# A change to a kernel

A Trainium2 kernel in Tile for eight cores. Each change is traced through the code before it is run; then its result is given, and at the end why.

## The inputs

The reference program's inputs, by name, type and shape, before any split over the cores:

~~~text
x: bfloat16 [4, 512, 32, 32]
L0_conv_w_q: bfloat16 [512, 512]
L0_conv_w_k: bfloat16 [512, 512]
L0_conv_w_v: bfloat16 [512, 512]
L0_conv_w_head: bfloat16 [8, 8]
L0_conv_in_gamma: bfloat16 [8]
L0_conv_in_beta: bfloat16 [8]
L0_conv_w_proj: bfloat16 [512, 512]
L0_conv_b_proj: bfloat16 [512]
L1_conv_q_params: bfloat16 [2, 9]
L1_conv_fc_w: bfloat16 [512, 9]
L1_conv_fc_b: bfloat16 [512]
L2_conv_Wq: bfloat16 [512, 512]
L2_conv_bq: bfloat16 [512]
L2_conv_Wkv: bfloat16 [1024, 512]
L2_conv_bkv: bfloat16 [1024]
L2_conv_Wp: bfloat16 [512, 512]
L2_conv_bp: bfloat16 [512]
L3_conv_mempool: bfloat16 [2048, 512]
~~~

## The kernel

This version passes the check below. Parts that the changes do not touch are left out, as marked.

~~~python
import ml_dtypes
import numpy as np
import concourse.bass as bass
import concourse.tile as tile
from concourse import mybir
from concourse.libnrt import (
    PhysicalAddress,
    get_dma_mask_from_physical,
    logical_to_physical_core_id,
)
from contextlib import ExitStack
BF = mybir.dt.bfloat16
F32 = mybir.dt.float32
ALU = mybir.AluOpType
ACTF = mybir.ActivationFunctionType
AX = mybir.AxisListType
GROUPS = [list(range(8))]
NM = 1
GOOD = 8 * 128 * 544
def input_shard_spec():
    return {
        "x": (("core_a", "core_b"), None, None, None),
    }
LO_R, HI_R = 1e-4, 1e13
SQ_SHIFT = 2.0**-25
def _bits(v, n):
    return [(v >> (n - 1 - i)) & 1 for i in range(n)]
def _invgray(g, n):
    b, acc = 0, 0
    for i in range(n - 1, -1, -1):
        acc ^= (g >> i) & 1
        b |= acc << i
    return b
def _consts():
    P = 128
    cols = {}
    parts = []
    def put(name, a):
        a = np.asarray(a, np.float32).reshape(P, -1)
        off = sum(x.shape[1] for x in parts)
        cols[name] = (off, a.shape[1])
        parts.append(a)
# ... lines 43 to 55 left out
    selv = np.zeros((P, P), np.float32)
    for gp in range(4):
        for g2 in range(2):
# ... lines 59 to 70 left out
    def putb(name, a):
        a = np.asarray(a, np.float32).reshape(P, -1)
        off = sum(x.shape[1] for x in bfparts)
        bfcols[name] = (off, a.shape[1])
        bfparts.append(a)
    putb("ident", np.eye(P))
    sg = np.ones((P, 4, 10), np.float32)
# ... lines 78 to 81 left out
    sel = np.zeros((P, P), np.float32)
# ... lines 83 to 94 left out
    for gp in range(4):
        for g2 in range(2):
# ... lines 97 to 99 left out
def kernel(tc, ins, outs):
    nc = tc.nc
    out = outs[0]
    V, S, G, T, SY = nc.vector, nc.scalar, nc.gpsimd, nc.tensor, nc.sync
# ... lines 104 to 107 left out
    with es:
# ... lines 109 to 111 left out
        cb = pp.tile([128, ba.shape[1]], BF, name="cb")
        cf = pp.tile([128, fa.shape[1]], F32, name="cf")
        def C(name):
            o, n = fcols[name]
            return cf[:, o : o + n]
        def CB(name):
            o, n = bcols[name]
            return cb[:, o : o + n]
        ident = CB("ident")
        mem = pp.tile([128, 16, 512], BF, name="mem")
        vecT = pp.tile([128, 32], F32, name="vecT")
        fcT = pp.tile([16, 512], BF, name="fcT")
        W1 = pp.tile([128, 3, 128], BF, name="W1")
        A1t = pp.tile([128, 4, 4], F32, name="A1t")
        A2t = pp.tile([128, 4, 4], F32, name="A2t")
        Mx = pp.tile([128, 2, 4, 4], F32, name="Mx")
        mxt = pp.tile([128, 4], F32, name="mxt")
        eps5 = pp.tile([128, 1], F32, name="eps5")
        V.memset(eps5[:], 1e-5)
        epsv = pp.tile([128, 1], F32, name="epsv")
        V.memset(epsv[:], 1e-5 - 1.0 / (1024.0 * 1024.0))
        onesb = pp.tile([128, 128], BF, name="onesb")
        V.memset(onesb[:], 1.0)
        scw = pp.tile([128, 8, 4], F32, name="scw")
        Wm = pp.tile([128, 4, 2, 16], BF, name="Wm")
        gam = pp.tile([128, 4], F32, name="gam")
        gmf = pp.tile([128, 2, 8], F32, name="gmf")
        whb = pp.tile([128, 8, 8], BF, name="whb")
        gmb = pp.tile([128, 2, 8], BF, name="gmb")
        qpb = pp.tile([128, 18], BF, name="qpb")
        vecs = pp.tile([32, 128], BF, name="vecs")
        fcn = pp.tile([128, 4, 9], BF, name="fcn")
        Kt = pp.tile([128, 2, 4, 512], BF, name="Kt")
        Vb = pp.tile([128, 2, 8, 4, 128], BF, name="Vb")
        alr = [pp.tile([128, 4], F32, name=f"alr{i}") for i in range(NM)]
        K2 = pp.tile([128, 2, 4, 512], BF, name="K2")
        V2 = pp.tile([128, 2, 4, 8, 65], BF, name="V2")
        st1r = [pp.tile([128, 8], F32, name=f"st1r{i}") for i in range(NM)]
        st3r = [pp.tile([128, 8], F32, name=f"st3r{i}") for i in range(NM)]
        rv = [nc.dram_tensor(f"rv{i}", [4, 4, 4, 128, 2, 2, 64], BF) for i in range(NM)]
        flg = pp.tile([128, 16], F32, name="flg")
        flr = pp.tile([128, 8, 16], F32, name="flr")
# ... lines 154 to 159 left out
        nvec = off
        def vcol(nm, k, n=1):
            return vecT[:, voff[nm] + k : voff[nm] + k + n]
        xv = ins["x"][0].rearrange("(k p) h w -> p k (h w)", p=128)
        def small_loads():
            V.memset(vecs[:], 0.0)
            for nm, o in voff.items():
                n = ins[nm].shape[0] // 128
                G.dma_start(out=vecs[o : o + n, :], in_=ins[nm][:].rearrange("(k p) -> k p", p=128))
            G.dma_start(out=whb[:], in_=ins["L0_conv_w_head"][:, :].partition_broadcast(128))
            G.dma_start(out=gmb[:, 0, :], in_=ins["L0_conv_in_gamma"][:].partition_broadcast(128))
            G.dma_start(out=gmb[:, 1, :], in_=ins["L0_conv_in_beta"][:].partition_broadcast(128))
            G.dma_start(out=fcn[:], in_=ins["L1_conv_fc_w"][:, :].rearrange("(k p) q -> p k q", p=128))
        cce = None
        shared = [Kt[:], Vb[:], K2[:], V2[:], flr[:]] + [t[:] for t in st1r + st3r + alr] + [r[:, :, :, :, :, :, :] for r in rv]
        cc = es.enter_context(tc.collective(replica_groups=GROUPS, shared_outs=shared, sems=18 * NM + 1))
        def pair_send(dst, src, sem):
            for arm in tc.SwitchCoreId([mybir.EngineType.Pool], n=128):
                r = arm.logical % 8
                base = arm.logical - r
                me = arm.pa.phys
                peer = logical_to_physical_core_id(base + (r ^ 1), arm.node_id_4, trn_type="TRN2")
                pa = PhysicalAddress.from_phys(peer)
                d = dst(r) if callable(dst) else dst
                s_ = src(r) if callable(src) else src
                cc.remote_dma(d, s_, remote_sem=sem, pid=pa.pnc, routing_id=pa.rid, dma_engine_mask=get_dma_mask_from_physical(me, peer) & 0xFFFF)
        def whole(mode):
            safe = mode == 1
            sems = list(cc.sems[18 * mode : 18 * mode + 18])
            with tc.sbuf_pool(name=f"pf{mode}", bufs=1) as pf, ExitStack() as pes:
                _whole(safe, mode, sems, pf, pes)
        def _whole(safe, mode, sems, pf, pes):
# ... lines 192 to 196 left out
            def ps_sc(dt=F32):
                n = 512 if dt == F32 else 1024
                return psb[0].tile([128, 2, n], dt, name="sc", tag="sc", bufs=2)
            def ps_m(shape=(128, 512), dt=F32):
                if psb:
                    return psb[0].tile(list(shape), dt, name="pm", tag="pm", bufs=2)
                return psa.tile(list(shape), dt, name="pm", tag="pm", bufs=5)
            def ps_ot():
                return psa.tile([128, 512], F32, name="oT", tag="oT", bufs=2)
            def ps_po():
                return psb[0].tile([128, 2, 512], F32, name="po", tag="po", bufs=1)
            def small(shape, dt=F32, name="sm"):
                return pf.tile(shape, dt, name=name, tag=name, bufs=2)
            def raw(nk=4):
                return pf.tile([128, 4, 512], BF, name="raw", tag="raw", bufs=4)
            def wt():
                return pf.tile([128, 4, 512], BF, name="wT", tag="wT", bufs=6)
            def etile():
                return pf.tile([128, 1024], BF, name="E", tag="E", bufs=8)
            x = pf.tile([128, 4, 2, 512], BF, name="x", tag="x")
# ... lines 217 to 221 left out
            def load_w(ap, eng, nk=4):
                t = raw()
                eng.dma_start(out=t[:, 0:nk], in_=ap.rearrange("(k p) c -> p k c", p=128))
                return t
# ... lines 226 to 231 left out
            wpd = pf.tile([128, 4, 8, 2, 64], BF, name="wpd", tag="x1f")
# ... lines 233 to 251 left out
            grs_ins = []
            def group_rstd(st, gname):
                pg = ps_m((128, 2, 4))
                T.matmul(pg[:], lhsT=C(gname), rhs=st, start=True, stop=True)
                g = small([128, 2, 4], name="gst")
                V.tensor_copy(g[:], pg[:])
                var = small([128, 4], name="gvar")
                V.scalar_tensor_tensor(var[:], g[:, 0, :], -1.0, g[:, 0, :], ALU.mult, ALU.mult)
                V.tensor_tensor(var[:], g[:, 1, :], var[:], ALU.add)
                ln = small([128, 4], name="glnt")
                S.activation(ln[:], var[:], ACTF.Ln, bias=eps5[:])
                r = small([128, 4], name="grs")
                grs_ins.append(S.activation(r[:], ln[:], ACTF.Exp, scale=-0.5))
                return g, r
# ... lines 266 to 268 left out
            xcd = pf.tile([128, 4, 64, 16], BF, name="xcd", tag="xn")
# ... lines 270 to 282 left out
            def evac(dst, src):
                cp_i[0] += 1
                if cp_i[0] % 2:
                    V.tensor_copy(dst, src)
                else:
                    last_copy[0] = S.copy(dst, src)
            def transp(dst, w, nko, psfn, ev=evac):
                for kc in range(4):
                    pt = psfn((128, nko, 128), BF)
                    for ko in range(nko):
                        T.transpose(pt[:, ko, :], w[:, ko, kc * 128 : kc * 128 + 128], ident)
                    ev(dst[:, kc, : nko * 128], pt[:].rearrange("p a b -> p (a b)"))
            def transp_one(dst, w, kc, psfn, ev):
                pt = psfn((128, 4, 128), BF)
                for ko in range(4):
                    T.transpose(pt[:, ko, :], w[:, ko, kc * 128 : kc * 128 + 128], ident)
                ev(dst[:, kc, :], pt[:].rearrange("p a b -> p (a b)"))
            wkT, wqT, wvT = wt(), wt(), wt()
            wpj2 = pf.tile([128, 8, 512], BF, name="wpj2", tag="wpj2")
            Qo = pf.tile([128, 4, 8, 64], BF, name="Qo")
# ... lines 303 to 308 left out
            def kbd(l, o):
                for hh_ in range(2):
                    rows = slice(hh_ * 64, hh_ * 64 + 64)
                    dst = Kb[l][o // 2][rows, (o % 2) * 2 : (o % 2) * 2 + 2, :].rearrange("p a b -> p (a b)").rearrange("p (c s t) -> p c s t", s=2, t=16)
                    (V if l == 0 else G).tensor_copy(dst[:, :, hh_, :], Kt[rows, l, o, :].rearrange("p (c t) -> p c t", t=16))
# ... lines 314 to 326 left out
            if mode == 0:
# ... lines 328 to 335 left out
                with tc.issue_after(xni.ins):
                    whv = whb[:].rearrange("p g (k s) -> p g k s", s=2)
                    sct = pp.tile([128, 8, 4], F32, name="sct")
                    V.tensor_scalar(sct[:], whv[:, :, :, 0], C("half")[:, 0:1], None, ALU.mult)
                    V.scalar_tensor_tensor(scw[:], whv[:, :, :, 1], C("half")[:, 1:2], sct[:], ALU.mult, ALU.add)
                    wh1 = pp.tile([128, 8, 8], F32, name="wh1")
                    V.tensor_tensor(wh1[:], whb[:], C("hsel").unsqueeze(1).to_broadcast([128, 8, 8]), ALU.mult)
                    wh2 = pp.tile([128, 8], F32, name="wh2")
# ... lines 344 to 348 left out
                    gt = pp.tile([128, 4], F32, name="gt")
# ... lines 350 to 374 left out
            rhv = pf.tile([64, 8], BF, name="rhv")
# ... lines 376 to 380 left out
            bia = pf.tile([128, 4, 8], F32, name="bia")
            V.tensor_tensor(bia[:], pcv[:], gmf[:, 1, :].unsqueeze(1).to_broadcast([128, 4, 8]), ALU.mult)
            V.tensor_tensor(bia[:], bia[:], vcol("L0_conv_b_proj", 0, 4).unsqueeze(2).to_broadcast([128, 4, 8]), ALU.add)
            xb = pf.tile([128, 4, 512], F32, name="xb", tag="xb")
            cc.wait_inc(sK, 16, acquire=[Kt[:]])
            if not safe:
                Kb[1] = [wt(), wt()]
# ... lines 388 to 404 left out
            sx = pf.tile([128, 4, 512], F32, name="sx", tag="x1f")
            st1 = pf.tile([128, 2, 4], F32, name="st1")
            s1 = pf.tile([128, 2, 4, 2], F32, name="s1")
            V.memset(s1[:, 1, :, 1:2], 0.0)
            rall = pf.tile([128, 32], F32, name="rall")
            stt_ = psa.tile([128, 512], F32, name="stt", tag="stt", bufs=1)
# ... lines 411 to 432 left out
            stc = pf.tile([128, 512], F32, name="stc")
            rcb = pf.tile([128, 512], BF, name="rcb")
            ss = pf.tile([128, 2], F32, name="ss")
            ssd = pf.tile([128, 4], F32, name="ssd")
            ob0 = pf.tile([128, 4, 512], F32, name="ob0")
            def half_norm(h, outp, bank):
                hs = slice(h * 256, h * 256 + 256)
                lns = pf.tile([128, 256], F32, name="lns", tag="lns")
                S.activation(lns[:], stp[:, hs], ACTF.Ln)
                S.activation(rcb[:, hs], lns[:], ACTF.Exp, scale=-1.0)
                pbq = bank()
                T.matmul(pbq[:, 0:256], lhsT=CB("selq"), rhs=rcb[:, hs], start=True, stop=True)
                r2t = pf.tile([128, 512], F32, name="r2t", tag="r2t")
                S.activation(r2t[:, 0:256], pbq[:, 0:256], ACTF.Square)
                S.copy(stc[:, hs], stp[:, hs])
                V.scalar_tensor_tensor(r2t[:, 256:512], stp[:, hs], 1.0, r2t[:, 0:256], ALU.mult, ALU.mult, accum_out=ss[:, h : h + 1])
                if h == 0:
                    V.tensor_scalar(ssd[:], C("gmask"), ss[:, 0:1], None, ALU.mult)
                else:
                    V.scalar_tensor_tensor(ssd[:], C("gmask"), ss[:, 1:2], ssd[:], ALU.mult, ALU.add)
                for p in range(2):
                    pb = bank()
                    for g2 in range(2):
                        gp = 2 * p + g2
                        T.matmul(pb[:, g2 * 256 : g2 * 256 + 256], lhsT=CB("selb")[:, gp * 128 : gp * 128 + 128], rhs=rcb[:, hs], start=True, stop=True)
                    if safe:
                        rbs = pf.tile([128, 512], F32, name="rbs", tag="E", bufs=8)[:]
                    else:
                        rbs = sx[:, 2 + p, :]
                    S.copy(rbs, pb)
                    V.tensor_tensor(ob0[:, 2 * p : 2 * p + 2, hs], outp(h, p), rbs.rearrange("p (a b) -> p a b", a=2), ALU.mult)
            cc_v = [False]
            def vwait():
                if not cc_v[0]:
                    cc_v[0] = True
                    cc.wait_inc(sV, 16, acquire=[Vb[:, 1]])
            if safe:
                vwait()
                for gp in range(4):
                    eqs = [wt() for _ in range(4)]
                    pog = ps_ot()
                    for s_ in range(2):
                        g = 2 * gp + s_
                        Qg = pf.tile([128, 4, 1024], BF, name="Qg", tag="Qg", bufs=2)
# ... lines 477 to 512 left out
            else:
                bank = lambda: ps_m()[:]
                oTs, rws, Es, sqs = {}, {}, {}, {}
                def raw_scores(D, n):
                    if n == 0:
                        rws[D] = pf.tile([128, 8, 256], BF, name="rw", tag="Qg", bufs=2)
# ... lines 519 to 545 left out
                def stats(D, n):
                    h, d = D // 8, D % 8
                    src = Es if n == 0 else sqs
                    for j in range(2):
                        for gp in range(4):
                            T.matmul(stt_[32 * gp : 32 * gp + 32, h * 256 : h * 256 + 256], lhsT=CB("ind")[:, 32 * n : 32 * n + 32], rhs=src[D, j][:, gp * 256 : gp * 256 + 256], start=(d == 0 and j == 0 and n == 0), stop=(d == 7 and j == 1 and n == 1))
                def pv(D):
                    h, d = D // 8, D % 8
                    if d == 0:
                        oTs[h] = [ps_ot(), ps_ot()]
                    for j in range(2):
                        b = 2 * d + j
                        for gp in range(4):
                            T.matmul(oTs[h][gp // 2][:, (gp % 2) * 256 : (gp % 2) * 256 + 256], lhsT=Vb[:, b // 8, b % 8, gp, :], rhs=Es[D, j][:, gp * 256 : gp * 256 + 256], start=(b == 0 and gp % 2 == 0), stop=(b == 15 and gp % 2 == 1))
# ... lines 560 to 578 left out
                half_norm(1, lambda h, p: oTs[1][p][:].rearrange("p (a b) -> p a b", a=2), bank)
            pal = ps_m((128, 16))
            T.matmul(pal[:, 0:4], lhsT=C("selv"), rhs=ssd[:], start=True, stop=True)
            als = small([128, 4], name="als")
            V.tensor_copy(als[:], pal[:, 0:4])
            pair_send(alr[mode][:], als[:], sA)
            cc.wait_inc(sA, 16, acquire=[alr[mode][:]])
            al = small([128, 4], name="al")
            V.tensor_tensor(al[:], als[:], alr[mode][:], ALU.add)
            lnv = small([128, 4], name="lnv")
            S.activation(lnv[:], al[:], ACTF.Ln, bias=epsv[:])
            S.activation(al[:], lnv[:], ACTF.Exp, scale=-0.5)
            V.tensor_tensor(al[:], al[:], gam[:], ALU.mult)
            obw = wt()
            x1f = pf.tile([128, 4, 512], F32, name="x1f", tag="x1f")
            for gp in range(4):
                if gp % 2 == 0:
                    V.tensor_scalar(obw[:, gp, :], ob0[:, gp, :], al[:, gp : gp + 1], None, ALU.mult)
                else:
                    S.activation(obw[:, gp, :], ob0[:, gp, :], ACTF.Copy, scale=al[:, gp : gp + 1])
            pjs = []
            for o in range(4):
                if o % 2 == 0:
                    pjs.append([ps_m(), ps_m()])
                cs_ = slice((o % 2) * 256, (o % 2) * 256 + 256)
                for j in range(8):
                    for s_ in range(2):
                        rows = slice(s_ * 64, s_ * 64 + 64)
                        T.matmul(pjs[-1][s_][:, cs_], lhsT=wpj2[rows, j, o * 128 : o * 128 + 128], rhs=obw[rows, :, j * 64 : j * 64 + 64], start=(j == 0), stop=(j == 7))
                for s_ in range(2):
                    V.scalar_tensor_tensor(
                        x1f[:, o, :].rearrange("p (a s t) -> p s a t", s=2, t=64)[:, s_],
                        pjs[-1][s_][:, cs_].rearrange("p (a t) -> p a t", t=64),
                        1.0,
                        xb[:, o, :].rearrange("p (a s t) -> p s a t", s=2, t=64)[:, s_],
                        ALU.mult, ALU.add, accum_out=s1[:, 0, o, s_ : s_ + 1],
                    )
                jk = etile()
                S.activation(jk[:, 0:512], x1f[:, o, :], ACTF.Square, accum_out=s1[:, 1, o, 0:1])
            V.reduce_sum(st1[:].rearrange("p a b -> p (a b)"), s1[:].rearrange("p a b c -> p (a b) c"), axis=AX.X)
            st1f = st1[:].rearrange("p a b -> p (a b)")
            pair_send(st1r[mode][:], st1f, s1s)
            cc.wait_inc(s1s, 16, acquire=[st1r[mode][:]])
            sc_ = pf.tile([128, 2, 4], F32, name="sc_")
            scf = sc_[:].rearrange("p a b -> p (a b)")
            V.tensor_tensor(scf, st1f, st1r[mode][:], ALU.add)
            g1, r1 = group_rstd(scf, "gms")
            ri1 = small([128, 4], name="ri1v")
            V.reciprocal(ri1[:], r1[:])
            mean = small([128, 4], name="mean")
            V.tensor_scalar(mean[:], sc_[:, 0, :], 1.0 / 1024.0, None, ALU.mult)
            yc = small([128, 4], name="yc")
            V.tensor_tensor(yc[:], mean[:], g1[:, 0, :], ALU.subtract)
            yv = small([128, 4], BF, name="yv")
            V.tensor_tensor(yv[:], yc[:], r1[:], ALU.mult)
            pu = ps_m((128, 16))
            T.matmul(pu[:, 0:4], lhsT=W1[:, 0, :], rhs=yv[:], start=True, stop=True)
            vmx = small([128, 8, 4], name="vmx")
            V.tensor_tensor(vmx[:], Mx[:].rearrange("p a b c -> p (a b) c"), pu[:, 0:4].unsqueeze(1).to_broadcast([128, 8, 4]), ALU.mult)
            vsx = small([128, 2, 4], BF, name="vsx")
            with nc.allow_low_precision("bf16 matmul operand"):
                V.reduce_sum(vsx[:].rearrange("p a b -> p (a b)"), vmx[:], axis=AX.X)
            pph = ps_m((128, 16))
            for s_ in range(2):
                T.matmul(pph[:, 0:4], lhsT=W1[:, 1 + s_, :], rhs=vsx[:, s_, :], start=(s_ == 0), stop=(s_ == 1))
            prb = small([128, 4], BF, name="prb")
            S.activation(prb[:], pph[:, 0:4], ACTF.Square)
            pz = ps_m((16, 16))
            for k in range(4):
                T.matmul(pz[0:10, 0:1], lhsT=CB("sg")[:, k * 10 : k * 10 + 10], rhs=prb[:, k : k + 1], start=(k == 0), stop=(k == 3))
            zb = small([16, 1], BF, name="zb")
            V.tensor_copy(zb[0:10, :], pz[0:10, 0:1])
            plg = ps_m((128, 16))
            T.matmul(plg[:, 4:5], lhsT=CB("sel")[0:10, :], rhs=zb[0:10, :], start=True, stop=True)
            for k in range(4):
                T.matmul(plg[:, k : k + 1], lhsT=fcT[0:10, k * 128 : k * 128 + 128], rhs=zb[0:10, :], start=True, stop=True)
            nr = small([128, 1], name="nr")
            V.reciprocal(nr[:], plg[:, 4:5])
            lg = small([128, 4], name="lg")
            V.scalar_tensor_tensor(lg[:], plg[:, 0:4], nr[:], vcol("L1_conv_fc_b", 0, 4), ALU.mult, ALU.add)
            ex = small([128, 4], name="ex")
            S.activation(ex[:], lg[:], ACTF.Exp, scale=-1.0)
            A1 = small([128, 4], name="A1")
            B1 = small([128, 4], name="B1")
            er = small([128, 4], name="er")
            V.scalar_tensor_tensor(ex[:], ex[:], 1.0, ri1[:], ALU.add, ALU.mult)
            V.reciprocal(er[:], ex[:])
            V.tensor_scalar(A1[:], er[:], 1.0, None, ALU.add)
            V.scalar_tensor_tensor(B1[:], g1[:, 0, :], -1.0, er[:], ALU.mult, ALU.mult)
            var = small([128, 4], name="cvar")
            V.scalar_tensor_tensor(var[:], mean[:], -1.0, mean[:], ALU.mult, ALU.mult)
            V.scalar_tensor_tensor(var[:], sc_[:, 1, :], 1.0 / 1024.0, var[:], ALU.mult, ALU.add)
            st2 = small([128, 2, 4], name="st2")
            tmp4 = small([128, 4], name="tmp4")
            V.tensor_tensor(tmp4[:], er[:], yc[:], ALU.mult)
            V.tensor_tensor(st2[:, 0, :], tmp4[:], mean[:], ALU.add)
            av = small([128, 4], name="av")
            V.tensor_tensor(av[:], A1[:], var[:], ALU.mult)
            V.tensor_tensor(av[:], av[:], A1[:], ALU.mult)
            V.tensor_tensor(st2[:, 1, :], st2[:, 0, :], st2[:, 0, :], ALU.mult)
            V.tensor_tensor(st2[:, 1, :], st2[:, 1, :], av[:], ALU.add)
            g2, r2_ = group_rstd(st2[:].rearrange("p a b -> p (a b)"), "gm")
            A2 = small([128, 4], name="A2")
            B2 = small([128, 4], name="B2")
            V.tensor_tensor(B2[:], B1[:], g2[:, 0, :], ALU.subtract)
            V.tensor_tensor(A2[:], A1[:], r2_[:], ALU.mult)
            V.tensor_tensor(B2[:], B2[:], r2_[:], ALU.mult)
            if mode == 0:
                okl = pf.tile([128, 512], F32, name="okl", tag="E", bufs=8)
                V.tensor_scalar(okl[:], stc[:], C("rng")[:, 1:2], None, ALU.is_le)
                okm = pf.tile([128, 512], F32, name="okm", tag="E", bufs=8)
                V.scalar_tensor_tensor(okm[:], stc[:], C("rng")[:, 0:1], okl[:], ALU.is_ge, ALU.mult, accum_out=flg[:, 0:1])
            def ps_sct(shape, dt):
                return psb[0].tile(list(shape), dt, name="sct_", tag="sc", bufs=2) if psb else psa.tile(list(shape), dt, name="oT", tag="oT", bufs=2)
            w2qT, w2kT, w2vT, w2pT = wt(), wt(), wt(), wt()
            for dstw, srcw in ((w2kT, w2k_n), (w2qT, w2q_n), (w2vT, w2v_n), (w2pT, w2p_n)):
                transp(dstw, srcw, 4, ps_sct, S.copy)
            memT = [pf.tile([128, 4, 1024], BF, name="memT", tag=tg) for tg in ("x", "xn")]
            def mem_tr(it, ev=S.copy):
                pt = ps_sct((128, 4, 128), BF)
                for kc in range(4):
                    T.transpose(pt[:, kc, :], mem[:, it, kc * 128 : kc * 128 + 128], ident)
                ev(memT[it // 8][:, :, (it % 8) * 128 : (it % 8) * 128 + 128], pt[:])
            for it in range(10):
                mem_tr(it)
# ... lines 704 to 713 left out
            def k2(o):
                pk = ps_m()
                for k in range(4):
                    T.matmul(pk[:], lhsT=w2kT[:, k, o * 128 : o * 128 + 128], rhs=hT[:, k, :], start=(k == 0), stop=(k == 3))
                V.tensor_scalar(K2[:, 0, o, :], pk[:], vcol("L2_conv_bkv", o), None, ALU.add)
            def k2send(part):
                a, b, sem = ((0, 1, sK2), (1, 4, sK2b))[part]
                pair_send(K2[:, 1, a:b].rearrange("p a b -> p (a b)"), K2[:, 0, a:b].rearrange("p a b -> p (a b)"), sem)
            def q2(o):
                pq = ps_m()
                for k in range(4):
                    T.matmul(pq[:], lhsT=w2qT[:, k, o * 128 : o * 128 + 128], rhs=hT[:, k, :], start=(k == 0), stop=(k == 3))
                V.tensor_scalar(Q2[:, o, :], pq[:], vcol("L2_conv_bq", o), 0.125, ALU.add, ALU.mult)
            def vproj(t):
                pq = ps_m()
                for k in range(4):
                    T.matmul(pq[:], lhsT=hT[:, k, t * 128 : t * 128 + 128], rhs=w2vT[:, k, :], start=(k == 0), stop=(k == 3))
                V.tensor_copy(V2[:, 0, t, :, 0:64], pq[:].rearrange("p (h d) -> p h d", d=64))
# ... lines 732 to 750 left out
            def proj_early(ph):
                pqs.append(ps_sc())
                for o in (2 * ph, 2 * ph + 1):
                    for c in range(3):
                        T.matmul(pqs[ph][:, o % 2, :], lhsT=w2pT[:, c, o * 128 : o * 128 + 128], rhs=oT2[:, c, :], start=(c == 0), stop=False)
            def v2(t, h):
                return V2[:, t // 4, t % 4, h, :]
            def k2wait(part):
                a, b, sem = ((0, 1, sK2), (1, 4, sK2b))[part]
                cc.wait_inc(sem, 16, acquire=[K2[:, 1, a:b]])
            def v2send():
                pair_send(V2[:, 1].rearrange("p a b c -> p (a b c)"), V2[:, 0].rearrange("p a b c -> p (a b c)"), sV2)
            def v2wait():
                cc.wait_inc(sV2, 16, acquire=[V2[:, 1]])
            def gpsimd_x2():
                for k in range(4):
                    G.tensor_scalar(x2f[:, k, :], x1f[:, k, :], A1[:, k : k + 1], B1[:, k : k + 1], ALU.mult, ALU.add)
# ... lines 768 to 793 left out
            else:
                E2 = {}
                pos2 = {}
                def pv2(i):
                    o, t = i // 8, i % 8
                    if t == 0:
                        pos2[o] = ps_po()
                    if t == 4 and o == 0:
                        v2wait()
                    po = pos2[o]
                    for s_ in range(2):
                        for qb in range(4):
                            T.matmul(
                                po[:, s_, qb * 65 : qb * 65 + 65],
                                lhsT=E2[i][:, s_ * 512 + qb * 128 : s_ * 512 + qb * 128 + 128],
                                rhs=v2(t, 2 * o + s_),
                                start=(t == 0 and qb == 0),
                                stop=(t == 7 and qb == 3),
                            )
                    if t == 7:
                        if o == 3:
                            proj_early(0)
                        l2_epilogue(o, po)
                LAG = 5
# ... lines 818 to 843 left out
            x3f = pf.tile([128, 4, 512], F32, name="x3f", tag="xb")
            st3 = pf.tile([128, 2, 4], F32, name="st3")
# ... lines 846 to 855 left out
            if mode == 0:
# ... lines 857 to 860 left out
                cc.remote_dma_broadcast_einops(flr[:], flg[:], remote_sem=cc.sems[18 * NM], repeat="R p f -> S p R f")
            cc.wait_inc(s3s, 16, acquire=[st3r[mode][:]])
            for it in range(10, 16):
                mem_tr(it, S.copy if it % 2 else V.tensor_copy)
# ... lines 865 to 870 left out
            PT = [raw() for _ in range(4)]
            ob3 = pf.tile([128, 4, 4, 128], BF, name="ob3")
            outd = out[:, :, :, :].rearrange("b (k p) h w -> k p b (h w)", p=128)
            att, m16s, m8s, nms, nbs, pas, ees, pms, pts, pqs3 = ({} for _ in range(10))
            def A_(tb, h):
                pas[tb, h] = ps_sc()
                for k in range(4):
                    for j in range(2):
                        T.matmul(pas[tb, h][:, j, :], lhsT=q3[:, k, tb * 128 : tb * 128 + 128], rhs=memT[h][:, k, j * 512 : j * 512 + 512], start=(k == 0), stop=(k == 3))
            def C_(tb, h):
                if h == 0:
                    att[tb] = pf.tile([128, 2, 1024], F32, name="at", tag="wpj2") if tb == 2 else pf.tile([128, 2, 1024], F32, name="at", tag="Qg", bufs=2)
                S.copy(att[tb][:, h, :], pas[tb, h][:].rearrange("p a b -> p (a b)"))
            def X_(tb, h):
                if h == 0:
                    m16s[tb] = small([128, 16], name="m16")
                V.max(m16s[tb][:, h * 8 : h * 8 + 8], att[tb][:, h, :])
            def K_(tb):
                m8s[tb] = small([128, 8], name="m8")
                V.max(m8s[tb][:], m16s[tb][:])
                nms[tb] = small([128, 1], name="nm")
                V.tensor_scalar(nms[tb][:], m8s[tb][:, 0:1], -1.0, None, ALU.mult)
            def E_(tb):
                sm = small([128, 1], name="smm")
                e8 = small([128, 8], name="e8")
                S.activation(e8[:], m8s[tb][:], ACTF.Exp, bias=nms[tb][:], accum_out=sm[:])
                ls = small([128, 1], name="ls")
                S.activation(ls[:], sm[:], ACTF.Ln)
                nbs[tb] = small([128, 1], name="nb")
                V.tensor_tensor(nbs[tb][:], nms[tb][:], ls[:], ALU.subtract)
                ees[tb] = wt()[:].rearrange("p a b -> p (a b)")
                pms[tb] = wt()[:].rearrange("p a b -> p (a b)")
            def EX_(tb, h):
                S.activation(ees[tb][:, h * 1024 : h * 1024 + 1024], att[tb][:, h, :], ACTF.Exp, bias=nbs[tb][:])
            def M_(tb, h):
                hs = slice(h * 1024, h * 1024 + 1024)
                V.scalar_tensor_tensor(pms[tb][:, hs], att[tb][:, h, :], m8s[tb][:, 7:8], ees[tb][:, hs], ALU.is_ge, ALU.mult)
            def P_(tb, i8):
                pts[tb, i8] = ps_m((128, 8, 128), BF)
                for i in range(8):
                    it = i8 * 8 + i
                    T.transpose(pts[tb, i8][:, i, :], pms[tb][:, it * 128 : it * 128 + 128], ident)
            def V_(tb, i8, ev):
                for i4 in (2 * i8, 2 * i8 + 1):
                    ev(PT[i4][:, :, tb * 128 : tb * 128 + 128], pts[tb, i8][:, (i4 % 2) * 4 : (i4 % 2) * 4 + 4, :])
            def F_(tb, c):
                if c == 0:
                    pqs3[tb] = ps_sc()
                for it in range(16):
                    T.matmul(pqs3[tb][:, c // 2, (c % 2) * 128 : (c % 2) * 128 + 128], lhsT=mem[:, it, c * 128 : c * 128 + 128], rhs=PT[it // 4][:, it % 4, tb * 128 : tb * 128 + 128], start=(it == 0), stop=(it == 15))
# ... lines 921 to 938 left out
            def store(tb, c0, n):
                sem = sO[tb] if tb < 3 else sO[3 + c0]
                for arm in tc.SwitchCoreId([mybir.EngineType.Pool, mybir.EngineType.SP], n=128):
                    if arm.logical % 8 == 0:
                        cc.wait_inc(sem, 64, acquire=[rv[mode][tb, c0 : c0 + n]])
                        for c in range(c0, c0 + n):
                            SY.dma_start(
                                out=outd[c][:, :, tb * 256 : tb * 256 + 256],
                                in_=rv[mode][tb, c].rearrange("b p g h t -> p b (g h t)"),
                            )
            with tc.manual_schedule(engines={mybir.EngineType.PE, mybir.EngineType.DVE, mybir.EngineType.Activation}):
                def ACX(tb, h):
                    A_(tb, h)
                    C_(tb, h)
                    X_(tb, h)
                def EM(tb, h):
                    EX_(tb, h)
                    M_(tb, h)
# ... lines 957 to 1017 left out
        hh = pp.tile([128, 18], F32, name="hh")
        ki = pp.tile([128, 18], mybir.dt.int32, name="ki")
        kf = pp.tile([128, 18], F32, name="kf")
        ab = pp.tile([128, 18], F32, name="ab")
        s1 = pp.tile([128, 18], F32, name="s1")
        c1 = pp.tile([128, 18], F32, name="c1")
        cs = pp.tile([128, 2, 9], F32, name="cs")
        sn = pp.tile([128, 2, 9], F32, name="sn")
        pio2 = pp.tile([128, 1], F32, name="pio2")
        def quantum_angles():
            PI = float(np.pi)
# ... lines 1029 to 1040 left out
        def quantum():
# ... lines 1042 to 1047 left out
            va = pp.tile([128, 3, 7], F32, name="va")
            vb = pp.tile([128, 3, 7], F32, name="vb")
            vt = pp.tile([128, 3, 7], F32, name="vt")
# ... lines 1051 to 1059 left out
            kr = pp.tile([128, 2, 128], F32, name="kr")
            for m in range(3):
# ... lines 1062 to 1064 left out
                L = 2
# ... lines 1066 to 1071 left out
            rr = pp.tile([128, 2, 2, 2, 2], F32, name="rr")
# ... lines 1073 to 1090 left out
        whole(0)
        cc.wait_inc(cc.sems[18 * NM], 16, acquire=[flr[:]])
        fsum = pp.tile([128, 1], F32, name="fsum")
        V.reduce_sum(fsum[:], flr[:].rearrange("p a b -> p (a b)"), axis=AX.X)
        if NM > 1:
            with tc.psum_pool(name="psf", bufs=1) as psf:
                pfl = psf.tile([128, 1], F32, name="pfl")
                T.matmul(pfl[:], lhsT=C("ones"), rhs=fsum[:], start=True, stop=True)
                bad_i = pp.tile([128, 1], mybir.dt.int32, name="bad_i")
# ... lines 1100 to 1104 left out
~~~

## The check

Each version is built for the chip and then run in the instruction-level simulator with its race detector on. The run must end, and the outputs must be finite and agree with the reference within bounds. A version can fail by a data race, a semaphore race, a deadlock, NaN or inf, wrong values, a read of memory that it has not written, or a refusal by the build. The simulator fills memory that was never written with NaN and refuses most reads of bytes that still belong to an earlier tile. Tile gives a tile its slot at its first write; tiles of one tag take their slots in the order in which the code first writes them, while other ready work may be reordered; a deadlock over slots is found when the kernel is built.

## Change 1, to the kernel above

~~~diff
--- before.py
+++ after.py
@@ -444,7 +444,6 @@
                 T.matmul(pbq[:, 0:256], lhsT=CB("selq"), rhs=rcb[:, hs], start=True, stop=True)
                 r2t = pf.tile([128, 512], F32, name="r2t", tag="r2t")
                 S.activation(r2t[:, 0:256], pbq[:, 0:256], ACTF.Square)
-                S.copy(stc[:, hs], stp[:, hs])
                 V.scalar_tensor_tensor(r2t[:, 256:512], stp[:, hs], 1.0, r2t[:, 0:256], ALU.mult, ALU.mult, accum_out=ss[:, h : h + 1])
                 if h == 0:
                     V.tensor_scalar(ssd[:], C("gmask"), ss[:, 0:1], None, ALU.mult)
@@ -461,6 +460,7 @@
                         rbs = sx[:, 2 + p, :]
                     S.copy(rbs, pb)
                     V.tensor_tensor(ob0[:, 2 * p : 2 * p + 2, hs], outp(h, p), rbs.rearrange("p (a b) -> p a b", a=2), ALU.mult)
+                S.copy(stc[:, hs], stp[:, hs])
             cc_v = [False]
             def vwait():
                 if not cc_v[0]:
@@ -576,131 +576,156 @@
                             S.copy(oh0[:, 1, :], oTs[0][1][:])
                         if D == 10:
                             half_norm(0, lambda h, p: oh0[:, p, :].rearrange("p (a b) -> p a b", a=2), bank)
-                half_norm(1, lambda h, p: oTs[1][p][:].rearrange("p (a b) -> p a b", a=2), bank)
-            pal = ps_m((128, 16))
-            T.matmul(pal[:, 0:4], lhsT=C("selv"), rhs=ssd[:], start=True, stop=True)
-            als = small([128, 4], name="als")
-            V.tensor_copy(als[:], pal[:, 0:4])
-            pair_send(alr[mode][:], als[:], sA)
-            cc.wait_inc(sA, 16, acquire=[alr[mode][:]])
-            al = small([128, 4], name="al")
-            V.tensor_tensor(al[:], als[:], alr[mode][:], ALU.add)
-            lnv = small([128, 4], name="lnv")
-            S.activation(lnv[:], al[:], ACTF.Ln, bias=epsv[:])
-            S.activation(al[:], lnv[:], ACTF.Exp, scale=-0.5)
-            V.tensor_tensor(al[:], al[:], gam[:], ALU.mult)
+            def ps_sct(shape, dt):
+                if psb:
+                    return psb[0].tile(list(shape), dt, name="sct_", tag="sc", bufs=2)
+                nf[0] += 1
+                if nf[0] % 3 == 0:
+                    return psa.tile(list(shape), dt, name="stf", tag="stt", bufs=1)
+                return psa.tile(list(shape), dt, name="oT", tag="oT", bufs=2)
+            nf = [0]
             obw = wt()
-            x1f = pf.tile([128, 4, 512], F32, name="x1f", tag="x1f")
-            for gp in range(4):
-                if gp % 2 == 0:
-                    V.tensor_scalar(obw[:, gp, :], ob0[:, gp, :], al[:, gp : gp + 1], None, ALU.mult)
-                else:
-                    S.activation(obw[:, gp, :], ob0[:, gp, :], ACTF.Copy, scale=al[:, gp : gp + 1])
-            pjs = []
-            for o in range(4):
-                if o % 2 == 0:
-                    pjs.append([ps_m(), ps_m()])
-                cs_ = slice((o % 2) * 256, (o % 2) * 256 + 256)
-                for j in range(8):
-                    for s_ in range(2):
-                        rows = slice(s_ * 64, s_ * 64 + 64)
-                        T.matmul(pjs[-1][s_][:, cs_], lhsT=wpj2[rows, j, o * 128 : o * 128 + 128], rhs=obw[rows, :, j * 64 : j * 64 + 64], start=(j == 0), stop=(j == 7))
-                for s_ in range(2):
-                    V.scalar_tensor_tensor(
-                        x1f[:, o, :].rearrange("p (a s t) -> p s a t", s=2, t=64)[:, s_],
-                        pjs[-1][s_][:, cs_].rearrange("p (a t) -> p a t", t=64),
-                        1.0,
-                        xb[:, o, :].rearrange("p (a s t) -> p s a t", s=2, t=64)[:, s_],
-                        ALU.mult, ALU.add, accum_out=s1[:, 0, o, s_ : s_ + 1],
-                    )
-                jk = etile()
-                S.activation(jk[:, 0:512], x1f[:, o, :], ACTF.Square, accum_out=s1[:, 1, o, 0:1])
-            V.reduce_sum(st1[:].rearrange("p a b -> p (a b)"), s1[:].rearrange("p a b c -> p (a b) c"), axis=AX.X)
-            st1f = st1[:].rearrange("p a b -> p (a b)")
-            pair_send(st1r[mode][:], st1f, s1s)
-            cc.wait_inc(s1s, 16, acquire=[st1r[mode][:]])
-            sc_ = pf.tile([128, 2, 4], F32, name="sc_")
-            scf = sc_[:].rearrange("p a b -> p (a b)")
-            V.tensor_tensor(scf, st1f, st1r[mode][:], ALU.add)
-            g1, r1 = group_rstd(scf, "gms")
-            ri1 = small([128, 4], name="ri1v")
-            V.reciprocal(ri1[:], r1[:])
-            mean = small([128, 4], name="mean")
-            V.tensor_scalar(mean[:], sc_[:, 0, :], 1.0 / 1024.0, None, ALU.mult)
-            yc = small([128, 4], name="yc")
-            V.tensor_tensor(yc[:], mean[:], g1[:, 0, :], ALU.subtract)
-            yv = small([128, 4], BF, name="yv")
-            V.tensor_tensor(yv[:], yc[:], r1[:], ALU.mult)
-            pu = ps_m((128, 16))
-            T.matmul(pu[:, 0:4], lhsT=W1[:, 0, :], rhs=yv[:], start=True, stop=True)
-            vmx = small([128, 8, 4], name="vmx")
-            V.tensor_tensor(vmx[:], Mx[:].rearrange("p a b c -> p (a b) c"), pu[:, 0:4].unsqueeze(1).to_broadcast([128, 8, 4]), ALU.mult)
-            vsx = small([128, 2, 4], BF, name="vsx")
-            with nc.allow_low_precision("bf16 matmul operand"):
-                V.reduce_sum(vsx[:].rearrange("p a b -> p (a b)"), vmx[:], axis=AX.X)
-            pph = ps_m((128, 16))
-            for s_ in range(2):
-                T.matmul(pph[:, 0:4], lhsT=W1[:, 1 + s_, :], rhs=vsx[:, s_, :], start=(s_ == 0), stop=(s_ == 1))
-            prb = small([128, 4], BF, name="prb")
-            S.activation(prb[:], pph[:, 0:4], ACTF.Square)
-            pz = ps_m((16, 16))
-            for k in range(4):
-                T.matmul(pz[0:10, 0:1], lhsT=CB("sg")[:, k * 10 : k * 10 + 10], rhs=prb[:, k : k + 1], start=(k == 0), stop=(k == 3))
-            zb = small([16, 1], BF, name="zb")
-            V.tensor_copy(zb[0:10, :], pz[0:10, 0:1])
-            plg = ps_m((128, 16))
-            T.matmul(plg[:, 4:5], lhsT=CB("sel")[0:10, :], rhs=zb[0:10, :], start=True, stop=True)
-            for k in range(4):
-                T.matmul(plg[:, k : k + 1], lhsT=fcT[0:10, k * 128 : k * 128 + 128], rhs=zb[0:10, :], start=True, stop=True)
-            nr = small([128, 1], name="nr")
-            V.reciprocal(nr[:], plg[:, 4:5])
-            lg = small([128, 4], name="lg")
-            V.scalar_tensor_tensor(lg[:], plg[:, 0:4], nr[:], vcol("L1_conv_fc_b", 0, 4), ALU.mult, ALU.add)
-            ex = small([128, 4], name="ex")
-            S.activation(ex[:], lg[:], ACTF.Exp, scale=-1.0)
-            A1 = small([128, 4], name="A1")
-            B1 = small([128, 4], name="B1")
-            er = small([128, 4], name="er")
-            V.scalar_tensor_tensor(ex[:], ex[:], 1.0, ri1[:], ALU.add, ALU.mult)
-            V.reciprocal(er[:], ex[:])
-            V.tensor_scalar(A1[:], er[:], 1.0, None, ALU.add)
-            V.scalar_tensor_tensor(B1[:], g1[:, 0, :], -1.0, er[:], ALU.mult, ALU.mult)
-            var = small([128, 4], name="cvar")
-            V.scalar_tensor_tensor(var[:], mean[:], -1.0, mean[:], ALU.mult, ALU.mult)
-            V.scalar_tensor_tensor(var[:], sc_[:, 1, :], 1.0 / 1024.0, var[:], ALU.mult, ALU.add)
-            st2 = small([128, 2, 4], name="st2")
-            tmp4 = small([128, 4], name="tmp4")
-            V.tensor_tensor(tmp4[:], er[:], yc[:], ALU.mult)
-            V.tensor_tensor(st2[:, 0, :], tmp4[:], mean[:], ALU.add)
-            av = small([128, 4], name="av")
-            V.tensor_tensor(av[:], A1[:], var[:], ALU.mult)
-            V.tensor_tensor(av[:], av[:], A1[:], ALU.mult)
-            V.tensor_tensor(st2[:, 1, :], st2[:, 0, :], st2[:, 0, :], ALU.mult)
-            V.tensor_tensor(st2[:, 1, :], st2[:, 1, :], av[:], ALU.add)
-            g2, r2_ = group_rstd(st2[:].rearrange("p a b -> p (a b)"), "gm")
-            A2 = small([128, 4], name="A2")
-            B2 = small([128, 4], name="B2")
-            V.tensor_tensor(B2[:], B1[:], g2[:, 0, :], ALU.subtract)
-            V.tensor_tensor(A2[:], A1[:], r2_[:], ALU.mult)
-            V.tensor_tensor(B2[:], B2[:], r2_[:], ALU.mult)
-            if mode == 0:
-                okl = pf.tile([128, 512], F32, name="okl", tag="E", bufs=8)
-                V.tensor_scalar(okl[:], stc[:], C("rng")[:, 1:2], None, ALU.is_le)
-                okm = pf.tile([128, 512], F32, name="okm", tag="E", bufs=8)
-                V.scalar_tensor_tensor(okm[:], stc[:], C("rng")[:, 0:1], okl[:], ALU.is_ge, ALU.mult, accum_out=flg[:, 0:1])
-            def ps_sct(shape, dt):
-                return psb[0].tile(list(shape), dt, name="sct_", tag="sc", bufs=2) if psb else psa.tile(list(shape), dt, name="oT", tag="oT", bufs=2)
-            w2qT, w2kT, w2vT, w2pT = wt(), wt(), wt(), wt()
-            for dstw, srcw in ((w2kT, w2k_n), (w2qT, w2q_n), (w2vT, w2v_n), (w2pT, w2p_n)):
-                transp(dstw, srcw, 4, ps_sct, S.copy)
+            w2kT, w2qT, w2vT, w2pT = wt(), wt(), wt(), wt()
             memT = [pf.tile([128, 4, 1024], BF, name="memT", tag=tg) for tg in ("x", "xn")]
-            def mem_tr(it, ev=S.copy):
+            def mem_tr(it, ev):
                 pt = ps_sct((128, 4, 128), BF)
                 for kc in range(4):
                     T.transpose(pt[:, kc, :], mem[:, it, kc * 128 : kc * 128 + 128], ident)
                 ev(memT[it // 8][:, :, (it % 8) * 128 : (it % 8) * 128 + 128], pt[:])
-            for it in range(10):
-                mem_tr(it)
+            fillers = []
+            for dw, sw in ((w2kT, w2k_n), (w2qT, w2q_n), (w2vT, w2v_n), (w2pT, w2p_n)):
+                for kc in range(4):
+                    fillers.append((lambda dw, sw, kc: lambda fn, ev: transp_one(dw, sw, kc, fn, ev))(dw, sw, kc))
+            NMEM0 = 9
+            for it in range(NMEM0):
+                fillers.append((lambda it: lambda fn, ev: mem_tr(it, ev))(it))
+            def fill(ev, n=1, fn=None):
+                for _ in range(n):
+                    if fillers:
+                        fillers.pop(0)(fn or ps_sct, ev)
+            VC, SC = V.tensor_copy, S.copy
+            with tc.manual_schedule(engines={mybir.EngineType.PE, mybir.EngineType.DVE, mybir.EngineType.Activation}):
+                if not safe:
+                    half_norm(1, lambda h, p: oTs[1][p][:].rearrange("p (a b) -> p a b", a=2), bank)
+                pal = ps_m((128, 16))
+                T.matmul(pal[:, 0:4], lhsT=C("selv"), rhs=ssd[:], start=True, stop=True)
+                als = small([128, 4], name="als")
+                V.tensor_copy(als[:], pal[:, 0:4])
+                pair_send(alr[mode][:], als[:], sA)
+                fill(SC, 2, ps_m)
+                fill(VC, 1, ps_m)
+                fill(SC, 2, ps_m)
+                fill(VC, 1, ps_m)
+                cc.wait_inc(sA, 16, acquire=[alr[mode][:]])
+                al = small([128, 4], name="al")
+                V.tensor_tensor(al[:], als[:], alr[mode][:], ALU.add)
+                lnv = small([128, 4], name="lnv")
+                S.activation(lnv[:], al[:], ACTF.Ln, bias=epsv[:])
+                S.activation(al[:], lnv[:], ACTF.Exp, scale=-0.5)
+                V.tensor_tensor(al[:], al[:], gam[:], ALU.mult)
+                x1f = pf.tile([128, 4, 512], F32, name="x1f", tag="x1f")
+                for gp in range(4):
+                    if gp % 2 == 0:
+                        V.tensor_scalar(obw[:, gp, :], ob0[:, gp, :], al[:, gp : gp + 1], None, ALU.mult)
+                    else:
+                        S.activation(obw[:, gp, :], ob0[:, gp, :], ACTF.Copy, scale=al[:, gp : gp + 1])
+                pjs = []
+                for o in range(4):
+                    if o % 2 == 0:
+                        pjs.append([ps_m(), ps_m()])
+                    cs_ = slice((o % 2) * 256, (o % 2) * 256 + 256)
+                    for j in range(8):
+                        for s_ in range(2):
+                            rows = slice(s_ * 64, s_ * 64 + 64)
+                            T.matmul(pjs[-1][s_][:, cs_], lhsT=wpj2[rows, j, o * 128 : o * 128 + 128], rhs=obw[rows, :, j * 64 : j * 64 + 64], start=(j == 0), stop=(j == 7))
+                    for s_ in range(2):
+                        V.scalar_tensor_tensor(
+                            x1f[:, o, :].rearrange("p (a s t) -> p s a t", s=2, t=64)[:, s_],
+                            pjs[-1][s_][:, cs_].rearrange("p (a t) -> p a t", t=64),
+                            1.0,
+                            xb[:, o, :].rearrange("p (a s t) -> p s a t", s=2, t=64)[:, s_],
+                            ALU.mult, ALU.add, accum_out=s1[:, 0, o, s_ : s_ + 1],
+                        )
+                    jk = etile()
+                    S.activation(jk[:, 0:512], x1f[:, o, :], ACTF.Square, accum_out=s1[:, 1, o, 0:1])
+                V.reduce_sum(st1[:].rearrange("p a b -> p (a b)"), s1[:].rearrange("p a b c -> p (a b) c"), axis=AX.X)
+                st1f = st1[:].rearrange("p a b -> p (a b)")
+                pair_send(st1r[mode][:], st1f, s1s)
+                fill(SC, 3)
+                cc.wait_inc(s1s, 16, acquire=[st1r[mode][:]])
+                sc_ = pf.tile([128, 2, 4], F32, name="sc_")
+                scf = sc_[:].rearrange("p a b -> p (a b)")
+                V.tensor_tensor(scf, st1f, st1r[mode][:], ALU.add)
+                g1, r1 = group_rstd(scf, "gms")
+                fill(VC)
+                ri1 = small([128, 4], name="ri1v")
+                V.reciprocal(ri1[:], r1[:])
+                mean = small([128, 4], name="mean")
+                V.tensor_scalar(mean[:], sc_[:, 0, :], 1.0 / 1024.0, None, ALU.mult)
+                yc = small([128, 4], name="yc")
+                V.tensor_tensor(yc[:], mean[:], g1[:, 0, :], ALU.subtract)
+                yv = small([128, 4], BF, name="yv")
+                V.tensor_tensor(yv[:], yc[:], r1[:], ALU.mult)
+                fill(SC, 2)
+                fill(VC)
+                pu = ps_m((128, 16))
+                T.matmul(pu[:, 0:4], lhsT=W1[:, 0, :], rhs=yv[:], start=True, stop=True)
+                vmx = small([128, 8, 4], name="vmx")
+                V.tensor_tensor(vmx[:], Mx[:].rearrange("p a b c -> p (a b) c"), pu[:, 0:4].unsqueeze(1).to_broadcast([128, 8, 4]), ALU.mult)
+                vsx = small([128, 2, 4], BF, name="vsx")
+                with nc.allow_low_precision("bf16 matmul operand"):
+                    V.reduce_sum(vsx[:].rearrange("p a b -> p (a b)"), vmx[:], axis=AX.X)
+                pph = ps_m((128, 16))
+                for s_ in range(2):
+                    T.matmul(pph[:, 0:4], lhsT=W1[:, 1 + s_, :], rhs=vsx[:, s_, :], start=(s_ == 0), stop=(s_ == 1))
+                fill(VC, 2)
+                prb = small([128, 4], BF, name="prb")
+                S.activation(prb[:], pph[:, 0:4], ACTF.Square)
+                fill(SC)
+                pz = ps_m((16, 16))
+                for k in range(4):
+                    T.matmul(pz[0:10, 0:1], lhsT=CB("sg")[:, k * 10 : k * 10 + 10], rhs=prb[:, k : k + 1], start=(k == 0), stop=(k == 3))
+                zb = small([16, 1], BF, name="zb")
+                V.tensor_copy(zb[0:10, :], pz[0:10, 0:1])
+                plg = ps_m((128, 16))
+                T.matmul(plg[:, 4:5], lhsT=CB("sel")[0:10, :], rhs=zb[0:10, :], start=True, stop=True)
+                for k in range(4):
+                    T.matmul(plg[:, k : k + 1], lhsT=fcT[0:10, k * 128 : k * 128 + 128], rhs=zb[0:10, :], start=True, stop=True)
+                nr = small([128, 1], name="nr")
+                V.reciprocal(nr[:], plg[:, 4:5])
+                lg = small([128, 4], name="lg")
+                V.scalar_tensor_tensor(lg[:], plg[:, 0:4], nr[:], vcol("L1_conv_fc_b", 0, 4), ALU.mult, ALU.add)
+                ex = small([128, 4], name="ex")
+                S.activation(ex[:], lg[:], ACTF.Exp, scale=-1.0)
+                fill(VC)
+                fill(SC, 3)
+                A1 = small([128, 4], name="A1")
+                B1 = small([128, 4], name="B1")
+                er = small([128, 4], name="er")
+                V.scalar_tensor_tensor(ex[:], ex[:], 1.0, ri1[:], ALU.add, ALU.mult)
+                V.reciprocal(er[:], ex[:])
+                V.tensor_scalar(A1[:], er[:], 1.0, None, ALU.add)
+                V.scalar_tensor_tensor(B1[:], g1[:, 0, :], -1.0, er[:], ALU.mult, ALU.mult)
+                var = small([128, 4], name="cvar")
+                V.scalar_tensor_tensor(var[:], mean[:], -1.0, mean[:], ALU.mult, ALU.mult)
+                V.scalar_tensor_tensor(var[:], sc_[:, 1, :], 1.0 / 1024.0, var[:], ALU.mult, ALU.add)
+                st2 = small([128, 2, 4], name="st2")
+                tmp4 = small([128, 4], name="tmp4")
+                V.tensor_tensor(tmp4[:], er[:], yc[:], ALU.mult)
+                V.tensor_tensor(st2[:, 0, :], tmp4[:], mean[:], ALU.add)
+                av = small([128, 4], name="av")
+                V.tensor_tensor(av[:], A1[:], var[:], ALU.mult)
+                V.tensor_tensor(av[:], av[:], A1[:], ALU.mult)
+                V.tensor_tensor(st2[:, 1, :], st2[:, 0, :], st2[:, 0, :], ALU.mult)
+                V.tensor_tensor(st2[:, 1, :], st2[:, 1, :], av[:], ALU.add)
+                g2, r2_ = group_rstd(st2[:].rearrange("p a b -> p (a b)"), "gm")
+                A2 = small([128, 4], name="A2")
+                B2 = small([128, 4], name="B2")
+                V.tensor_tensor(B2[:], B1[:], g2[:, 0, :], ALU.subtract)
+                V.tensor_tensor(A2[:], A1[:], r2_[:], ALU.mult)
+                V.tensor_tensor(B2[:], B2[:], r2_[:], ALU.mult)
+            for it in range(NMEM0, 10):
+                mem_tr(it, S.copy)
             pa_es.close()
             psb.append(pes.enter_context(tc.psum_pool(name=f"psb{mode}", bufs=1)))
             hT = raw()
@@ -841,6 +866,11 @@
                             q2({7: 1, 10: 2, 14: 3}[i])
                     if i >= LAG:
                         pv2(i - LAG)
+            if mode == 0:
+                okl = pf.tile([128, 512], F32, name="okl", tag="E", bufs=8)
+                V.tensor_scalar(okl[:], stc[:], C("rng")[:, 1:2], None, ALU.is_le)
+                okm = pf.tile([128, 512], F32, name="okm", tag="E", bufs=8)
+                V.scalar_tensor_tensor(okm[:], stc[:], C("rng")[:, 0:1], okl[:], ALU.is_ge, ALU.mult, accum_out=flg[:, 0:1])
             x3f = pf.tile([128, 4, 512], F32, name="x3f", tag="xb")
             st3 = pf.tile([128, 2, 4], F32, name="st3")
             for o in range(4):
~~~

### Trace

1. The hunks in order.
 - Hunk 1: in `half_norm`, `S.copy(stc[:, hs], stp[:, hs])` leaves its place before the `accum_out=ss` instruction.
 - Hunk 2: the same copy goes to the end of `half_norm`, after the `p` loop. Touches `stp`, `stc`.
 - Hunk 3a: `half_norm(1, ...)` moves into a manual schedule under `if not safe`.
 - Hunk 3b: `ps_sct` moves up and gains a rotation over tags `oT` (bufs 2) and `stt` (bufs 1), counted by `nf`.
 - Hunk 3c: `obw`, `w2kT`, `w2qT`, `w2vT`, `w2pT` (tag `wT`) and `memT` (tags `x`, `xn`) are created earlier. `mem_tr` loses the default for `ev`.
 - Hunk 3d: the four `transp(...)` calls and `for it in range(10): mem_tr(it)` become closures in `fillers`, popped by `fill`. Tags `pm`, `oT`, `stt`.
 - Hunk 3e: the layer-1 chain is re-indented under `tc.manual_schedule` for PE, DVE and Activation, with `fill` calls between its lines. After it stands `for it in range(NMEM0, 10)`.
 - Hunk 4: `okl`/`okm` (tag `E`) move after the layer-2 loop. They write `flg[:, 0:1]`.

2. Hunks 1 and 2: does anything between the two places write `stp` or read `stc`? The printed lines between write `r2t`, `ss`, `ssd`, `pb`, `rbs` and `ob0`; none writes `stp`. The only readers of `stc` printed are `okl` and `okm`, which come later still. For h=0 the copy takes columns 0:256 and for h=1 columns 256:512, so `stc` is complete after `half_norm(1)`. The definition of `stp` is in omitted lines; by its use it holds the statistics accumulated in `stt_`. Closed by the last line of `half_norm`, which still covers both halves.

3. Hunk 3b: can the `stt` filler take the bank while statistics are live? `psa` holds `pm` 5 + `oT` 2 + `stt` 1 = 8 banks, so no bank is added. The first `ps_sct` call is in `fill(SC, 3)` after the s1 send, since the six fillers before it pass `ps_m`. By then `half_norm(1)` has issued its last `stp` read, the ACT copy. `stf` comes at nf=3 and gets the slot only once the accessors of `stt_` are done. The `oT` slots of `oTs[1]` are likewise read last by the `ob0` multiplies in `half_norm(1)`. Each transpose output is 4 × 128 × 2 = 1024 bytes, inside a 2 KiB bank. Transposes overwrite, so `has_written` state left there does not matter. The bank reuse holds.

4. Hunk 3c: can tag `wT` (6 slots) block? At most the five tiles `obw`, `w2kT`, `w2qT`, `w2vT`, `w2pT` live together. Earlier holders such as `wkT`, `wqT` and `Kb[1]` belong to projections and scores whose results feed `half_norm(1)`. First writes run `w2kT` (fillers 1–4), `w2qT` (5–6), then `obw`, then `w2vT`, `w2pT`. Five fit in six. The `raw` sources `w2k_n` and so on are loaded in omitted lines and were read by the old calls too; the new reads only come slightly earlier, and a read waits on its load.

5. Hunk 3e, the fixed queue orders: does some engine wait on work queued behind it?
 - First trip: PE runs `pal`, then six transpose groups in `pm`. ACT and DVE evacuate them before the `al` instructions that depend on the peer. The send needs only `als`, which DVE writes before the fillers. Five `pm` slots recycle through those copies.
 - Middle: DVE runs the `yv` product, a VC copy, then `vmx`, which needs `pu`. PE runs the transposes, then `pu`, then `pph`. The VC copy needs only transposes issued before `pu`.
 - Late: ACT runs `ex`, then three SC copies; PE has issued `plg`, then the four groups. nf=14 needs an `oT` slot freed by an earlier copy in those queues.
 No cycle appears in these orders.

6. Hunk 3d: does the number of pops equal the number of closures? Four weights × four `kc` gives 16, then `NMEM0 = 9` adds `mem_tr(0)` to `mem_tr(8)`: 25 in all. The pops, in code order:
 - before the sA wait: 2 + 1 + 2 + 1 = 6;
 - `fill(SC, 3)` after the s1 send: 9;
 - `fill(VC)` after `group_rstd`: 10;
 - `fill(SC, 2)` and `fill(VC)` after `yv`: 13;
 - `fill(VC, 2)` after `pph`: 15;
 - `fill(SC)` after `prb`: 16;
 - `fill(VC)` and `fill(SC, 3)` after `ex`: 20.
 So pops 1–16 do the four weights and pops 17–20 do `mem_tr(0)` to `mem_tr(3)`. Five closures, `mem_tr(4)` to `mem_tr(8)`, stay in the list.

7. Is there a drain after the chain? The lines after `B2` are `for it in range(NMEM0, 10): mem_tr(it, S.copy)`, which is only it=9, and then `pa_es.close()`. `fill` and `fillers` are names introduced by this diff, and no other added line calls them. `group_rstd` and `half_norm` are printed and do not call `fill`. The later loop `for it in range(10, 16)` supplies only 10 to 15. Omitted, unchanged lines had no cause to repeat 4 to 8, because the old `range(10)` covered them.

8. Who then reads the missing blocks? `mem_tr(it)` writes `memT[it // 8][:, :, (it % 8) * 128 : ...+128]`. Missing are columns 512:1024 of `memT[0]` (it 4–7) and columns 0:128 of `memT[1]` (it 8). `A_(tb, h)` multiplies `rhs=memT[h][:, k, j * 512 : j * 512 + 512]` for j=0 and 1. At h=0, j=1 the whole operand, columns 512:1024, was never written through `memT[0]`. The tag `x` slot held the tile `x`, `[128, 4, 2, 512]` bf16, of the same 8192 bytes per partition, so those bytes still belong to the earlier tile `x`. At h=1, j=0 the first 128 columns are missing under tag `xn`, last used by earlier tiles such as `xcd`. The read is refused on any schedule.

9. Hunk 4: is `flg` ready for the broadcast? `okm` writes `flg[:, 0:1]` before the `if mode == 0` block that sends `flg`, and `stc` has its own tile. The two `E` slots are taken after the layer-2 E tiles. No fault here.

10. Weighing: queue orders, slots and banks close in steps 2 to 5 and 9. The count of 20 pops against 25 closures is certain, and `A_` at h=0, j=1 meets it first, as a read of bytes no line wrote for `memT[0]`. The forecast is a refused read of another tile's data, ahead of any wrong value in the output.

Verdict before the run: it reads memory that it has not written, or goes out of bounds (chance of passing: 4 in 100).

### Result

The version read memory that it had not written, or went out of bounds.

~~~text
concourse.bass_interp.WorkerFailure: Worker process crashed during simulation: 5 (exit code 1), 6 (exit code 1)
Worker 5 raised RuntimeError: Attempt to read data for sbuf tensor memT_2807 (id: 187) accessed memory that's potentially conflicting with
- x_156 (line 216, id: 46)
(The other workers' errors are in this exception's `raised`, and on stderr.)
~~~

## Trying a fix

Steps 6 to 8 found this fault: 20 pops against 25 closures leave `mem_tr(4)` to `mem_tr(8)` unrun. The refused read of `memT_2807` is that of `memT[0]`, in tag `x`, whose unwritten bytes still belong to `x_156`, created at line 216.

~~~diff
--- before.py
+++ after.py
@@ -725,4 +725,5 @@
                 V.tensor_tensor(A2[:], A1[:], r2_[:], ALU.mult)
                 V.tensor_tensor(B2[:], B2[:], r2_[:], ALU.mult)
+            fill(S.copy, len(fillers))
             for it in range(NMEM0, 10):
                 mem_tr(it, S.copy)
~~~

The drain pops the last five closures before `mem_tr(9)`, so all 25 run and blocks 0 to 9 are written; the later loop adds 10 to 15. `psa` is still open, and `nf` runs 15 to 19 over the existing `oT` and `stt` slots, so no bank is added. The drain stands outside the manual schedule, so it fixes no new queue order. A second fault behind the refused read, in the layer-3 part or the moved `okl`/`okm`, remains possible but unlikely. Chance of passing: 92 in 100.

The patched version passed the check.

The run confirms that draining the list before `mem_tr(9)` cures the fault in the simulator; the patched version was not run on a chip. The fixed order of the chain stays, and no order beyond the need is added. The five drained groups of four transposes get no chosen place among the chain's instructions, and their five copies all go to ScalarE. More `fill` calls inside the manual schedule would also have emptied the list.

## Why change 1 failed

The deciding rule comes from the check: the simulator refuses most reads of bytes that still belong to an earlier tile. Before the change `for it in range(10)` called `mem_tr` directly, so blocks 0 to 9 were emitted whatever the rest of the chain did. That the refused reader is the matmul in `A_` is likely, as no instruction is named. A chip would be harmed too: by the code, the scores of the 640 missing memory rows would come from stale bytes, giving wrong values (not run).

The trace in hindsight. The forecast was right, and steps 6 to 8 decided it. Step 4's order of first writes, `w2kT`, `w2qT`, `obw`, `w2vT`, `w2pT`, holds. Step 5's "nf=14 needs an `oT` slot" holds too: it names the last `ps_sct` call inside the manual schedule, as 20 pops less 6 through `ps_m` are 14, and 14 % 3 = 2. Steps 2 and 4 rested partly on left-out lines, for `stp` and the weight loads. The patched version keeps the same manual order and rotation, and its pass supports steps 3 and 5.

To carry over. When direct calls become a list of deferred closures, count the closures against the pops and check that the remainder is drained before the first reader of what they write.
